# A change to a kernel

A Trainium2 kernel in raw Bass. Each change is traced through the code before it is run; then its result is given, and at the end why.

## The kernel

This version passes the check below. Parts that the changes do not touch are left out, as marked.

~~~python
from contextlib import ExitStack
import concourse.bass as bass
from concourse import mybir
F32 = mybir.dt.float32
BF16 = mybir.dt.bfloat16
ACT = mybir.ActivationFunctionType
ALU = mybir.AluOpType
AX_X = mybir.AxisListType.X
ds = bass.ds
P = 128
B = 8
H = W = 32
T = H * W
HALF = T // 2
NT = T // P
NH0 = 4
D0 = P // NH0
NH1 = P // 2
NHB = B * NH1
NE = 8
HG = 4
NG = NHB // HG
BN_EPS0 = 1e-5
LN_EPS = 1e-5
RMS_EPS = 1e-6
BN_EPS = 1e-3
SCALE0 = D0 ** -0.5
SCALE1 = 2 ** -0.5
GUARD = 60.0
BIG = 3.0e38
INC = 16
QS = 256
STEPS = T // QS
SUB = 8
TURN = 2 * STEPS * SUB
GK = W
RB = P // GK
L_MOVE = NH0
L_EXP = 9
L_SUM = 10
L_NORM = 23
L_PV = 24
L_OUT = L_PV + SUB
TAIL = L_OUT
STACK = 12
QROWS, KROWS = STACK + 3, STACK
UNITS = [(j, t) for j in range(NT) for t in range(j, NT)]
UPC = 3
CHUNKS = [UNITS[i:i + UPC] for i in range(0, len(UNITS), UPC)]
NC = len(CHUNKS)
CW = UPC * HG * P
PRING = 6
VW = 44
def runs(chunk, split_half):
    out = []
    for i, (j, t) in enumerate(chunk):
        if out and out[-1][1] == j and out[-1][2] + out[-1][3] == t and not (
                split_half and t == NT // 2):
            out[-1][3] += 1
        else:
            out.append([i, j, t, 1])
    return out
CHUNK_A = max(c for c, ch in enumerate(CHUNKS) if any(t < NT // 2 for _, t in ch))
PARAMS = ["L1_ffn_b1", "L1_ffn_g1", "L1_ffn_be1", "L1_ffn_m1", "L1_ffn_v1",
          "L1_ffn_b2", "L1_ffn_g2", "L1_ffn_be2", "L1_ffn_m2", "L1_ffn_v2"]
VECTORS = ["L0_conv_bn_gamma", "L0_conv_bn_beta", "L0_conv_bn_mean", "L0_conv_bn_var",
           "L0_conv_dw_w", "L0_conv_out_b"]
NPR = NE * len(PARAMS) + len(VECTORS)
def hybrid_kernel(nc, a, out):
    x_v = a["x"].rearrange("b c h w -> c b (h w)")
    out_v = out.rearrange("b c h w -> c b (h w)")
    parts0 = nc.dram_tensor("parts0", (B, 6, P, T), BF16, kind="Internal").ap()
    values0 = nc.dram_tensor("values0", (B, P, T), F32, kind="Internal").ap()
    qstack = nc.dram_tensor("qstack", (QROWS, NHB, T), BF16, kind="Internal").ap()
    kstack = nc.dram_tensor("kstack", (KROWS, NHB, T), BF16, kind="Internal").ap()
    attn1 = nc.dram_tensor("attn1", (NHB, 3, T), F32, kind="Internal").ap()
    with ExitStack() as ctx:
        def sb(name, shape, dt=F32):
            return ctx.enter_context(nc.sbuf_tensor(name, shape, dt))
        def sem(name):
            return ctx.enter_context(nc.semaphore(name))
        X = sb("X", [P, B, T])
        WT = sb("WT", [P, 8 * P])
# ... lines 84 to 86 left out
        PT = sb("PT", [P, NPR])
        CV = sb("CV", [P, 64])
# ... lines 89 to 91 left out
        bo = sb("bo", [NE, P])
        eps_c = sb("eps_c", [P, 5])
        sel = sb("sel", [P, NE, P])
        Yall = sb("Yall", [P, B, T])
# ... lines 96 to 98 left out
            def __init__(self, at=0):
                self.at = at
# ... lines 101 to 117 left out
        cut = Cut()
        WR = cut([8, P])
        PRr = cut([P])
        cut = Cut(8 * 1024)
# ... lines 122 to 125 left out
        cut = Cut()
# ... lines 127 to 130 left out
        RS = [cut([NH0, QS], BF16) for _ in range(2)]
# ... lines 132 to 139 left out
        cut = Cut()
# ... lines 141 to 154 left out
        cut = Cut(in_c)
        Qs = [Yall[:, 2 + 2 * k:4 + 2 * k, :].rearrange("p b t -> p (b t)").bitcast(BF16)
              .rearrange("p (h t) -> p h t", h=HG) for k in range(2)]
        Ks = [Yall[:, 6:8, :].rearrange("p b t -> p (b t)").bitcast(BF16).rearrange("p (h t) -> p h t", h=HG),
              cut([HG, T], BF16)]
        Vg = [cut([NT, VW]) for _ in range(2)]
        PR1 = [cut([CW]) for _ in range(PRING)]
        Oe = [Yall[:, 0, :], Yall[:, 1, :]]
        cut = Cut()
        exc = [cut([T]) for _ in range(2)]
        esq = cut([T])
        edev = cut([NT])
        edev_t = cut([P])
        num = [[cut([T]) for _ in range(2)] for _ in range(2)]
        den = [cut([T]) for _ in range(2)]
        rden = [cut([T]) for _ in range(2)]
        expand = cut([2, P])
        xsum = cut([T])
        cut = Cut(cut.at)
        W1, W2, Wo = [cut([NE, P]) for _ in range(3)]
        wB = cut([NE, T])
        wT = cut([T])
        lg = cut([NT, NE])
        lw = cut([NT, NE])
        lm = cut([NT])
        h1 = [cut([HALF]) for _ in range(2)]
        h2 = [cut([HALF]) for _ in range(2)]
        h2w = [cut([HALF]) for _ in range(2)]
        res = [cut([HALF]) for _ in range(2)]
        ps = ctx.enter_context(nc.psum_tensor("ps", [P, 8 * HALF], F32))
        def bank(k, n=1):
            return ps[:, k * HALF:(k + n) * HALF]
        c_scale0, c_bias0, c_wq, c_ck, c_t = 0, 1, 2, 4, 6
        c_A1, c_B1, c_A2, c_B2, c_sd = 8, 16, 24, 32, 40
        def cv(c, n=1):
            return CV[:, c:c + n]
        def param(name):
            if name in PARAMS:
                k = NE * PARAMS.index(name)
                return PT[:, k:k + NE]
            k = NE * len(PARAMS) + VECTORS.index(name)
            return PT[:, k:k + 1]
        def wt(what):
            k, n = {"q0": (0, P), "k0": (P, P), "v0": (2 * P, P), "out": (3 * P, P),
                    "qk1": (4 * P, 2 * P), "v1": (6 * P, P), "proj": (7 * P, P)}[what]
            return WT[:, k:k + n]
        w_loaded, ffn_w_loaded = sem("w_loaded"), sem("ffn_w_loaded")
# ... lines 202 to 220 left out
        c_stored = [sem("c_stored_low"), sem("c_stored_high")]
        ones_set, c_kept = sem("ones_set"), sem("c_kept")
        e_pe, e_dve, e_act = [sem(n) for n in ("e_pe", "e_dve", "e_act")]
        e_pe_next, e_dve_next, e_den = sem("e_pe_next"), sem("e_dve_next"), sem("e_den")
        e_sum = sem("e_sum")
        e_loaded, e_set = [sem("e_loaded_even"), sem("e_loaded_odd")], sem("e_set")
        d_init, d_init_k = sem("d_first_slot_set"), sem("d_more_slots_set")
        d_vinit = sem("d_value_slots_set")
        d_loaded = [sem("d_loaded_even"), sem("d_loaded_odd")]
        d_qk, d_exp, d_mask, d_pv = [sem(n) for n in ("d_scores", "d_exp", "d_mask", "d_pv")]
        d_v, d_ev = sem("d_values"), sem("d_copied_out")
        d_stored = [sem("d_stored_even"), sem("d_stored_odd")]
        f_mm, f_dve, f_exp, f_set = [sem(n) for n in ("f_mm", "f_dve", "f_exp", "f_set")]
        f_wbps, f_wbA, f_wbV = sem("f_wb_product"), sem("f_wb_copied_act"), sem("f_wb_copied_dve")
        g_h1, g_r1, g_h2, g_r2 = [sem(n) for n in ("g_h1", "g_relu1", "g_h2", "g_relu2")]
        g_w, g_y3, g_y, g_res = [sem(n) for n in ("g_weighted", "g_third", "g_sum", "g_res")]
        out_stored = [sem("out_stored_low"), sem("out_stored_high")]
        W_LOADS = 4 + len(PARAMS) + len(VECTORS) + 3
        FFN_LOADS = 5
        K_LOADS, Q_LOADS = 6, 6
        RS_LOADS = 3 * NH0
        NSTEP = B * STEPS
        C_STORES = 13
        MASKS = [2 * sum(j == t for j, t in ch) for ch in CHUNKS]
        def wait(eng, s, v):
            if isinstance(v, int) and v <= 0:
                return
            eng.wait_ge(s, v)
        def peeled(eng, n, body):
            body(0)
            with eng.Fori(1, n) as i:
                body(i)
        def turns(eng, body):
            body(0, range(TURN))
            with eng.Fori(1, B // 2) as i:
                body(i, range(TURN))
            body(B // 2, range(TAIL + 1))
        def in_range(i, k, lag):
            if not isinstance(i, int):
                return True
            return 0 <= i * TURN + k - lag < B // 2 * TURN
        def wait_moved(eng, i, st):
            if isinstance(i, int) and i * 2 * STEPS + st < 0:
                return
            eng.wait_ge(rs_loaded[st % 2], i * (STEPS * RS_LOADS * INC) + (st // 2 + 1) * (RS_LOADS * INC))
        class Steps:
            def __init__(self, s, names):
                self.s, self.names = s, names
            def after(self, eng, i, name):
                wait(eng, self.s, i * len(self.names) + self.names.index(name) + 1)
        def turn_parts(i):
            return i < B // 2, i > 0
        def turns_c(eng, body):
            for i in range(B // 2 + 1):
                body(i)
        two = (0, 1)
        five = range(5)
        CN = Steps(c_pe_next, ["z", "mean"])
        CX = Steps(c_dve_next, ["x"])
        CP = Steps(c_pe, ["var", "turn", "wide", "val"])
        CD = Steps(c_dve, ["xc", "rec", "xn"])
        CA = Steps(c_act, ["sq", "sd", "turned", "cv"])
        RP = Steps(r_pe, ["q", "k"])
        RD = Steps(r_dve, ["rq", "rk", "n0", "n1", "n2", "n3", "rest0", "rest1", "rest2", "rest3", "guard", "rest4"])
        RA = Steps(r_act, [f"s{k}" for k in range(4)] + ["sd0", "sd1", "abs0", "abs1"]
                   + [f"{n}{k}" for n in ("hi", "mid") for k in range(4)] + ["hi4", "mid4"])
        RG = Steps(r_pool, ["ss0", "ss1", "p0", "p1", "bound", "own"] + [f"lo{k}" for k in five])
        EN = Steps(e_pe_next, ["den", "z", "mean"])
        EX = Steps(e_dve_next, ["y", "x"])
        EP = Steps(e_pe, ["var", "turn", "wide"])
        ED = Steps(e_dve, ["xc", "rec", "xn"])
        ES = Steps(e_sum, ["sum"])
        EA = Steps(e_act, ["sq", "sd", "turned"])
        def hi_plane(k):
            return 3 * k
        def half(ap, th):
            return ap[:, th * HALF:(th + 1) * HALF]
        def flat(ap):
            return ap.rearrange("p n t -> p (n t)")
        block = ctx.enter_context(nc.Block())
        @block.sync
        def _(sp):
# ... lines 303 to 317 left out
            sp.dma_start(X[:, 2:B, :], x_v[:, 2:B, :]).then_inc(x_loaded_rest, INC)
            sp.dma_start(Wr[:, :], a["L1_ffn_Wr"]).then_inc(ffn_w_loaded, INC)
            sp.dma_start(bo[:, :], a["L1_ffn_bo"]).then_inc(ffn_w_loaded, INC)
            def store_parts(i):
                for par in range(2):
                    b = i * 2 + par
                    sp.wait_ge(a_lo, b * 2 + 2)
                    sp.dma_start(parts0[ds(b, 1)].rearrange("o k p t -> p (o k) t"), parts[par])\
                        .then_inc(a_stored[par], INC)
                    sp.dma_start(values0[ds(b, 1)].rearrange("o p t -> p (o t)"), v_out[par])\
                        .then_inc(a_stored[par], INC)
            with sp.Fori(0, B // 2 - 1) as i:
                store_parts(i)
            def load_k(b, par):
                for tile, kinds in ((K1, (3, 4, 3)), (K2, (5, 3, 4))):
                    for r, kind in enumerate(kinds):
                        src = parts0[ds(b, 1), kind].rearrange("o (n i) t -> i (o n) t", n=NH0)
                        sp.dma_start(tile[par][D0 * r:D0 * (r + 1), :, :], src).then_inc(k_loaded[par], INC)
            def load_q(b, th):
                for tile, kinds in ((Q1, (0, 0, 1)), (Q2, (0, 2, 1))):
                    for r, kind in reversed(list(enumerate(kinds))):
                        src = parts0[ds(b, 1), kind, :, th * HALF:(th + 1) * HALF]\
                            .rearrange("o (n i) t -> i (o n) t", n=NH0)
                        sp.dma_start(tile[th][D0 * r:D0 * (r + 1), :, :], src).then_inc(q_loaded[th], INC)
            def load_v(b, par):
                sp.dma_start(V0[par], values0[ds(b, 1)].rearrange("o p t -> p (o t)")).then_inc(v_loaded[par], INC)
            def feed(i, last=False):
                for st in range(2 * STEPS):
                    g = i * (2 * STEPS) + st
# ... lines 347 to 377 left out
            def store_stacks(i, th):
                RG.after(sp, i * 2 + th, "lo4")
                pl = planes[th]
                def rows(dram, r, k):
                    return dram[r:r + k, ds(i * P, P), th * HALF:(th + 1) * HALF].rearrange("r h t -> h r t")
                for d in range(2):
                    q, k, r = hi_plane(d), hi_plane(2 + d), 6 * d
                    sp.dma_start(rows(qstack, r, 3), pl[:, q:q + 1, :].to_broadcast([P, 3, HALF]))\
                        .then_inc(c_stored[th], INC)
                    sp.dma_start(rows(qstack, r + 3, 2), pl[:, q + 1:q + 2, :].to_broadcast([P, 2, HALF]))\
                        .then_inc(c_stored[th], INC)
                    sp.dma_start(rows(qstack, r + 5, 1), pl[:, q + 2:q + 3, :]).then_inc(c_stored[th], INC)
                    sp.dma_start(rows(kstack, r, 3), pl[:, k:k + 3, :]).then_inc(c_stored[th], INC)
                    sp.dma_start(rows(kstack, r + 3, 2), pl[:, k:k + 2, :]).then_inc(c_stored[th], INC)
                    sp.dma_start(rows(kstack, r + 5, 1), pl[:, k:k + 1, :]).then_inc(c_stored[th], INC)
                g = hi_plane(4)
                sp.dma_start(rows(qstack, STACK, 3), pl[:, g:g + 3, :]).then_inc(c_stored[th], INC)
            with sp.Fori(0, B // 2 - 1) as i:
                for th in range(2):
                    store_stacks(i, th)
            store_stacks(B // 2 - 1, 0)
            def load_group(g, par):
                sp.dma_start(Qs[par][0:QROWS, :, :], qstack[:, ds(g * HG, HG), :]).then_inc(d_loaded[par], INC)
                sp.dma_start(Ks[par][0:KROWS, :, :], kstack[:, ds(g * HG, HG), :]).then_inc(d_loaded[par], INC)
            def store_group(g, par):
                sp.wait_ge(d_ev, g * 2 + 2)
                for j in range(HG):
                    sp.dma_start(attn1[ds(g * HG + j, 1)].rearrange("o r t -> (o r) t"),
                                 Oe[par][32 * j:32 * j + 3, :]).then_inc(d_stored[par], INC)
            for th in range(2):
                sp.wait_ge(c_stored[th], (B // 2 - 1) * C_STORES * INC)
            sp.wait_ge(d_init, 1)
            sp.wait_ge(d_init_k, 1)
# ... lines 411 to 414 left out
            for th in range(2):
                sp.wait_ge(c_stored[th], B // 2 * C_STORES * INC)
            with sp.Fori(0, NG // 2 - 1) as i:
                for par in range(2):
                    g = i * 2 + par
                    sp.wait_ge(d_qk, g * NC + NC)
                    load_group(g + 2, par)
                    store_group(g, par)
            for par in range(2):
                store_group(NG - 2 + par, par)
            for par in range(2):
                sp.wait_ge(d_stored[par], NG // 2 * HG * INC)
            sp.wait_ge(d_pv, NG * NC)
            def load_pair(i, slot):
                if i > 1:
                    EN.after(sp, 2 * i - 3, "z")
                for par in range(2):
                    for d in range(2):
                        sp.dma_start(num[slot][par][d:P:2, :], attn1[ds((i * 2 + par) * NH1, NH1), d, :])\
                            .then_inc(e_loaded[slot], INC)
                sp.dma_start(den[slot], attn1[ds(i * P, P), 2, :]).then_inc(e_loaded[slot], INC)
            for i in range(B // 2):
                load_pair(i, i % 2)
                if i == 1:
                    for w, name in ((W1, "L1_ffn_W1"), (W2, "L1_ffn_W2"), (Wo, "L1_ffn_Wo")):
                        sp.dma_start(w, a[name].rearrange("e d h -> d e h")).then_inc(ffn_w_loaded, INC)
            with sp.Fori(0, B) as i:
                for th in range(2):
                    sp.wait_ge(g_res, i * 2 + th + 1)
                    sp.dma_start(out_v[:, ds(i, 1), th * HALF:(th + 1) * HALF].rearrange("p o t -> p (o t)"),
                                 res[th]).then_inc(out_stored[th], INC)
            for th in range(2):
                sp.wait_ge(out_stored[th], B * INC)
        @block.gpsimd
        def _(pool):
# ... lines 450 to 456 left out
            pool.affine_select(out=ident[:, :], in_=ident[:, :], compare_op=ALU.not_equal, fill=1.0, base=0,
                               pattern=[[-1, P]], channel_multiplier=1).then_inc(ident_set, 1)
            pool.affine_select(out=causal[:, :], in_=causal[:, :], compare_op=ALU.is_ge, fill=0.0, base=0,
                               pattern=[[1, P]], channel_multiplier=-1).then_inc(ident_set, 1)
            pool.memset(sel[0:NE, :, :], 0.0).then_inc(f_set, 1)
            pool.wait_ge(f_set, 1)
            pool.affine_select(out=sel[0:NE, :, :], in_=sel[0:NE, :, :], compare_op=ALU.not_equal, fill=1.0,
                               base=0, pattern=[[-1, NE], [0, P]], channel_multiplier=1).then_inc(f_set, 1)
            pool.wait_ge(f_set, 2)
            pool.wait_ge(ident_set, 4)
            made = [0]
            def constant(ins):
                made[0] += 1
                ins.then_inc(b_const, 1)
                pool.wait_ge(b_const, made[0])
# ... lines 472 to 494 left out
            def pool_b(i):
                for par in range(2):
                    g = i * 2 + par
                    pool.wait_ge(b_rmid, g + 1)
                    if par:
                        pool.wait_ge(rs_loaded[0], i * (RS_LOADS * INC) + RS_LOADS * INC)
                    else:
                        wait(pool, rs_loaded[1], i * (RS_LOADS * INC))
                    pool.tensor_tensor(rec_parts[:, 2, :], rec_rest, rec_parts[:, 1, :], ALU.subtract).then_inc(b_rlo, 1)
# ... lines 504 to 506 left out
            def pool_c(i):
                for par in range(2):
# ... lines 509 to 511 left out
                    if back:
                        for k in range(2):
                            RA.after(pool, m, f"s{2 * k + 1}")
                            pool.tensor_tensor(ss[k], ss[k], sqa[k], ALU.add).then_inc(r_pool, 1)
                        RD.after(pool, m, "n3")
                        pool.tensor_tensor(tmp[2], q0, k0, ALU.mult).then_inc(r_pool, 1)
                        pool.tensor_tensor(tmp[3], q1, k1, ALU.mult).then_inc(r_pool, 1)
                        RA.after(pool, m, "abs1")
                        pool.tensor_tensor(tmp[0], tmp[0], tmp[1], ALU.add).then_inc(r_pool, 1)
                        RG.after(pool, m, "p1")
                        pool.tensor_tensor(tmp[2], tmp[2], tmp[3], ALU.add).then_inc(r_pool, 1)
                    if back:
                        for k in range(5):
                            RA.after(pool, m, f"mid{k}")
                            r = hi_plane(k)
                            pool.tensor_tensor(planes[par][:, r + 2, :], rst[k], planes[par][:, r + 1, :],
                                               ALU.subtract).then_inc(r_pool, 1)
                    if n == B - 1:
                        CN.after(pool, B - 1, "z")
                        pool.memset(Qs[0], 0.0).then_inc(d_init, 1)
            turns_c(pool, pool_c)
            pool.wait_ge(d_vinit, 2)
            CA.after(pool, B - 1, "cv")
            def group_values(g, par):
                pool.tensor_copy(Vg[par][:, :, 0:3 * HG], V1[:, :, ds(g * (3 * HG), 3 * HG)]).then_inc(d_v, 1)
            def pool_d(i):
                for par in range(2):
                    g = i * 2 + par
                    wait(pool, d_pv, g * NC - NC)
                    group_values(g, par)
            peeled(pool, NG // 2, pool_d)
            pool.wait_ge(d_pv, NG * NC)
            pool.memset(expand, 0.0).then_inc(e_set, 1)
            pool.memset(xsum, 0.0).then_inc(e_set, 1)
            pool.wait_ge(e_set, 2)
            for par in range(2):
                e_v = expand[:, par, :].rearrange("p (h d) -> p h d", d=2)
                pool.affine_select(out=e_v, in_=e_v, compare_op=ALU.not_equal, fill=1.0, base=-NH1 * par,
                                   pattern=[[-1, NH1], [0, 2]], channel_multiplier=1).then_inc(e_set, 1)
        @block.scalar
        def _(act):
            act.wait_ge(w_turned, 1)
            w = bank(0, 2)
            act.activation(WT[:, 0:3 * P].rearrange("p (s n i) -> p n s i", s=3, n=NH0),
                           w[:, 0:3 * P].rearrange("p (n s i) -> p n s i", s=3, n=NH0), ACT.Copy).then_inc(w_copied, 1)
# ... lines 557 to 562 left out
            def act_a(i):
                for par in range(2):
                    b = i * 2 + par
                    wait(act, a_stored[par], i * (2 * INC))
                    for k in range(2):
                        act.wait_ge(a_mm, b * 3 + k + 1)
                        act.activation(parts[par][:, 3 * k, :], bank(2 * k, 2), ACT.Copy).then_inc(a_hi, 1)
                    act.wait_ge(a_mm, b * 3 + 3)
                    act.activation(v_out[par], bank(4, 2), ACT.Copy).then_inc(a_hi, 1)
                    for k in range(2):
                        act.wait_ge(a_rest, b * 2 + k + 1)
                        act.activation(parts[par][:, 3 * k + 1, :], rest0[k], ACT.Copy).then_inc(a_hi, 1)
# ... lines 575 to 579 left out
            def act_b(i, subs):
                for k in subs:
                    K = i * TURN + k
# ... lines 583 to 617 left out
            def act_c(i):
                for par in range(2):
# ... lines 620 to 651 left out
                    if back:
                        for k in range(2):
                            RD.after(act, m, f"n{k}")
                            act.activation(tmp[k], nrm[k], ACT.Abs, scale=cv(c_ck + k)).then_inc(r_act, 1)
                        wait(act, c_stored[par], (i - 1) * (C_STORES * INC))
                        for k in range(4):
                            RD.after(act, m, f"n{k}")
# ... lines 659 to 670 left out
            def act_d(i):
                for par in range(2):
                    for c in range(NC):
                        k = i * (2 * NC) + (par * NC + c)
                        s = (par * NC + c) % 2
                        act.wait_ge(d_qk, k + 1)
                        wait(act, d_pv, k - (PRING - 1))
                        act.activation(PR1[(par * NC + c) % PRING], bank(UPC * s, UPC), ACT.Exp).then_inc(d_exp, 1)
            peeled(act, NG // 2, act_d)
# ... lines 680 to 693 left out
                def relu2(k):
                    n, e = i * (2 * NE) + k, k % NE
                    act.wait_ge(g_h2, n + 1)
                    wait(act, g_w, n - 1)
                    act.activation(h2[k % 2], bank(2 + k % 2), ACT.Relu, bias=cv(c_B2 + e),
                                   scale=cv(c_A2 + e)).then_inc(g_r2, 1)
# ... lines 700 to 710 left out
        def _(pe):
# ... lines 712 to 736 left out
            def sums_of(i, k, K):
                if in_range(i, k, L_SUM):
                    c = (k - L_SUM) % TURN
                    kb, sl = c % SUB, c // SUB % 2
                    if kb == 0:
                        wait(pe, b_summed, i * (2 * STEPS) + (k - L_SUM) // SUB)
                    pe.wait_ge(b_exp, K * 2 + (2 - 2 * L_SUM))
                    for n in range(NH0):
                        mm = pe.matmul(bank(7)[GK * n:GK * (n + 1), 0:QS],
                                       window[:, GK - RB - RB * kb:2 * GK - RB - RB * kb], E0[sl][:, kb, n, :],
                                       start=kb == 0, stop=kb == SUB - 1, skip_group_check=True)
                    mm.then_inc(b_sum, 1)
            def pe_b(i, subs):
                for k in subs:
                    K = i * TURN + k
# ... lines 752 to 814 left out
            def image(ap, n, th):
                return ap[:, n, th * HALF:(th + 1) * HALF]
            def variance(squares, b, t_sem):
                for t in range(NT):
                    mm = pe.matmul(bank(b)[:, t:t + 1], squares[:, t * P:(t + 1) * P], mean_w[:, 0:1],
                                   start=True, stop=True)
                mm.then_inc(t_sem, 1)
            def widen(rows, b, t_sem):
                for t in range(NT):
                    mm = pe.matmul(bank(b, 2)[:, t * P:(t + 1) * P], sel[0:NT, t, :], rows[0:NT, :],
                                   start=True, stop=True)
                mm.then_inc(t_sem, 1)
            def project(n):
                CD.after(pe, n - 1, "xc")
                for th in range(2):
                    mm = pe.matmul(bank(th), wt("out"), image(Yall, n, th), start=True, stop=True)
                mm.then_inc(c_pe_next, 1)
            def mean_of(n):
                CX.after(pe, n, "x")
                for th in range(2):
                    mm = pe.matmul(bank(th), mean_w[:, :], image(X, n, th), start=True, stop=True)
                mm.then_inc(c_pe_next, 1)
            def queries_keys(m):
                RD.after(pe, m - 1, "n3")
                CD.after(pe, m // 2 * 2 + 1, "xn")
                pe.wait_ge(c_kept, m // 2 + 1)
                xns = [(half(xn[0], 0), xn_high)[m % 2], half(xn[1], m % 2)]
                for k in range(4):
                    for im in range(2):
                        mm = pe.matmul(bank(4 + k)[NH1 * im:NH1 * (im + 1), :],
                                       wt("qk1")[:, NH1 * k:NH1 * (k + 1)], xns[im], start=True, stop=True)
                    if k % 2:
                        mm.then_inc(r_pe, 1)
# ... lines 848 to 871 left out
            pe.wait_ge(b_out, NSTEP)
            pe.wait_ge(f_set, 2)
            project(0)
            mean_of(0)
            turns_c(pe, pe_c)
            RD.after(pe, B - 1, "n3")
            def scores1(i, par, c):
                if c == 0:
                    pe.wait_ge(d_loaded[par], i * (2 * INC) + 2 * INC)
                wait(pe, d_exp, i * (2 * NC) + (par * NC + c - 1))
                at = UPC * ((par * NC + c) % 2)
                for h in range(HG - 1):
# ... lines 884 to 891 left out
            def values1(i, par, c):
                g = i * 2 + par
                if MASKS[c]:
                    pe.wait_ge(d_mask, g * sum(MASKS) + sum(MASKS[:c + 1]))
                else:
                    pe.wait_ge(d_exp, g * NC + (c + 1))
                if c == 0:
                    pe.wait_ge(d_v, g + 1)
                    wait(pe, d_ev, g * 2 - 1)
                if c == 1:
                    wait(pe, d_ev, g * 2)
                pr = PR1[(par * NC + c) % PRING]
                for s, j, t, n in runs(CHUNKS[c], True):
                    high = t >= NT // 2
                    first = j == 0 and t in (0, NT // 2)
                    last = (j, t + n) in ((NT // 2 - 1, NT // 2), (NT - 1, NT))
                    o = bank(7 if high else 6)[:, (t - high * NT // 2) * P:(t + n - high * NT // 2) * P]
                    for h in range(HG):
                        if h < HG - 1:
                            rhs = pr[:, h * HALF + s * P:h * HALF + (s + n) * P]
                        else:
                            rhs = pr.rearrange("p (u c) -> p u c", u=UPC)[:, s:s + n, UPC * P:HG * P]
                        mm = pe.matmul(o[32 * h:32 * (h + 1), :], Vg[par][:, j, 3 * h:3 * h + 32], rhs,
                                       start=first, stop=last, skip_group_check=True)
                mm.then_inc(d_pv, 1)
            def pe_d(i, first=False, last=False):
                for k in range(2 * NC):
                    nk = k + 2
                    if nk < 2 * NC:
                        scores1(i, nk // NC, nk % NC)
                    elif not last:
                        scores1(i + 1, 0, nk - 2 * NC)
                    if k:
                        values1(i, (k - 1) // NC, (k - 1) % NC)
                    elif not first:
                        values1(i - 1, 1, NC - 1)
# ... lines 928 to 930 left out
            with pe.Fori(1, NG // 2 - 1) as i:
                pe_d(i)
            pe_d(NG // 2 - 1, last=True)
            values1(NG // 2 - 1, 1, NC - 1)
            pe.wait_ge(d_exp, NG * NC)
            pe.wait_ge(d_ev, 2 * NG)
            pe.wait_ge(e_set, 4)
            def divisors(n):
                par, slot = n % 2, n // 2 % 2
                pe.wait_ge(e_den, n // 2 + 1)
                EX.after(pe, n - 1, "y")
                for th in range(2):
                    mm = pe.matmul(bank(th), expand[:, par, :], half(rden[slot], th), start=True, stop=True)
                mm.then_inc(e_pe_next, 1)
            def attended(n):
                par, slot = n % 2, n // 2 % 2
                EX.after(pe, n, "y")
                EX.after(pe, n - 1, "x")
                for th in range(2):
                    mm = pe.matmul(bank(2 + th), wt("proj"), half(num[slot][par], th), start=True, stop=True)
                mm.then_inc(e_pe_next, 1)
            def attended_mean(n):
                EX.after(pe, n, "x")
                ED.after(pe, n - 1, "xc")
                for th in range(2):
                    mm = pe.matmul(bank(4 + th), mean_w[:, :], half(X[:, n, :], th), start=True, stop=True)
                mm.then_inc(e_pe_next, 1)
# ... lines 958 to 960 left out
            for n in range(B):
# ... lines 962 to 973 left out
                if n + 1 < B:
                    attended_mean(n + 1)
            pe.wait_ge(ffn_w_loaded, FFN_LOADS * INC)
            ES.after(pe, B - 1, "sum")
            for t in range(NT):
                mm = pe.matmul(bank(0)[:, t * NE:(t + 1) * NE], xsum[:, t * P:(t + 1) * P], Wr[:, :],
                               start=True, stop=True)
            mm.then_inc(f_mm, 1)
            pe.wait_ge(f_dve, 6)
            for t in range(NT):
                mm = pe.transpose(bank(2, 2)[0:NE, t * P:(t + 1) * P], lw[:, t, :], ident[:, :])
            mm.then_inc(f_mm, 1)
            pe.wait_ge(f_dve, 7)
            pe.wait_ge(f_set, 2)
            for e in range(NE):
                wait(pe, f_wbA if e % 2 == 0 else f_wbV, e // 2)
                for th in range(2):
                    mm = pe.matmul(bank(4 + 2 * (e % 2) + th), sel[0:NE, e, :], wT[0:NE, th * HALF:(th + 1) * HALF],
                                   start=True, stop=True)
                mm.then_inc(f_wbps, 1)
            pe.wait_ge(f_wbA, NE // 2)
            pe.wait_ge(f_wbV, NE // 2)
            def pe_f(i):
                def second(k):
                    n = i * (2 * NE) + k
                    pe.wait_ge(g_r1, n + 1)
                    wait(pe, g_r2, n - 1)
                    pe.matmul(bank(2 + k % 2), W2[:, k % NE, :], h1[k % 2], start=True, stop=True).then_inc(g_h2, 1)
                def third(k):
                    n, th, e = i * (2 * NE) + k, k // NE, k % NE
                    pe.wait_ge(g_w, n + 1)
                    if e == 0:
                        wait(pe, g_res, i * 2 + (th - 1))
                    pe.matmul(bank(4 + th), Wo[:, e, :], h2w[k % 2], start=e == 0, stop=False).then_inc(g_y3, 1)
                    if e == NE - 1:
                        pe.matmul(bank(4 + th), bo[:, :], wT[0:NE, th * HALF:(th + 1) * HALF],
                                  start=False, stop=True).then_inc(g_y, 1)
                for k in range(2 * NE):
                    n = i * (2 * NE) + k
                    wait(pe, g_r1, n - 1)
                    th = k // NE
                    pe.matmul(bank(k % 2), W1[:, k % NE, :],
                              Yall[:, ds(i, 1), th * HALF:(th + 1) * HALF].rearrange("p o t -> p (o t)"),
                              start=True, stop=True).then_inc(g_h1, 1)
                    if k >= 1:
                        second(k - 1)
                    if k >= 2:
                        third(k - 2)
                second(2 * NE - 1)
                third(2 * NE - 2)
                third(2 * NE - 1)
            peeled(pe, B, pe_f)
        @block.vector
        def _(dve):
            dve.wait_ge(w_turned, 2)
            dve.tensor_copy(PT[:, :], bank(2)[:, 0:NPR]).then_inc(param_step, 1)
            dve.wait_ge(param_step, 1)
            dve.tensor_scalar(cv(c_sd, NE), param("L1_ffn_v1"), BN_EPS, None, ALU.add).then_inc(param_step, 1)
            dve.tensor_scalar(cv(c_sd + NE, NE), param("L1_ffn_v2"), BN_EPS, None, ALU.add)
            dve.tensor_scalar(cv(c_sd + 2 * NE), param("L0_conv_bn_var"), BN_EPS0, None, ALU.add)\
                .then_inc(param_step, 1)
            step = [3]
            def chain(ins):
                step[0] += 1
                ins.then_inc(param_step, 1)
                dve.wait_ge(param_step, step[0])
# ... lines 1040 to 1056 left out
            def dve_a(i):
                for par in range(2):
                    b = i * 2 + par
                    wait(dve, a_mm, b * 3 - 3)
                    dve.tensor_scalar(xbn[par], X[:, ds(b, 1), :].rearrange("p o t -> p (o t)"), cv(c_scale0),
                                      cv(c_bias0), ALU.mult, ALU.add).then_inc(a_bn, 1)
                    for k in range(2):
                        dve.wait_ge(a_hi, b * 5 + (k + 1))
                        wait(dve, a_lo, b * 2 + (k - 1))
                        dve.tensor_tensor(rest0[k], bank(2 * k, 2), parts[par][:, 3 * k, :],
                                          ALU.subtract).then_inc(a_rest, 1)
# ... lines 1068 to 1072 left out
            def dve_b(i, subs):
                for k in subs:
                    K = i * TURN + k
# ... lines 1076 to 1098 left out
            def residual(n):
                CN.after(dve, n, "z")
                dve.scalar_tensor_tensor(X[:, n, :], bank(0, 2), param("L0_conv_out_b"), X[:, n, :],
                                         ALU.add, ALU.add).then_inc(c_dve_next, 1)
            def dve_c(i):
                for par in range(2):
# ... lines 1105 to 1139 left out
                    if back:
                        def rest(k):
                            RA.after(dve, m, f"hi{k}")
                            RG.after(dve, m - 1, f"lo{k}")
                            dve.tensor_tensor(rst[k], nrm[k], planes[par][:, hi_plane(k), :], ALU.subtract)\
                                .then_inc(r_dve, 1)
                        for k in range(4):
                            rest(k)
                        RG.after(dve, m, "own")
                        dve.scalar_tensor_tensor(guard, tmp[2], GUARD, tmp[0], ALU.add, ALU.min).then_inc(r_dve, 1)
                        rest(4)
            residual(0)
# ... lines 1152 to 1157 left out
            def copy_out(i, par, hh):
                g = i * 2 + par
                if hh == 0:
                    wait(dve, d_stored[par], i * (HG * INC))
                    dve.wait_ge(d_pv, g * NC + (CHUNK_A + 1))
                else:
                    dve.wait_ge(d_pv, g * NC + NC)
                dve.tensor_copy(half(Oe[par], hh), bank(6 + hh)).then_inc(d_ev, 1)
            def dve_d(i):
                for par in range(2):
                    for c in range(NC):
                        if MASKS[c]:
                            dve.wait_ge(d_exp, i * (2 * NC) + (par * NC + c + 1))
                            pr = PR1[(par * NC + c) % PRING]
                            for s, (j, t) in enumerate(CHUNKS[c]):
# ... lines 1173 to 1184 left out
                            copy_out(i, par, 0)
            peeled(dve, NG // 2, dve_d)
            copy_out(NG // 2 - 1, 1, 1)
            def summed(n):
                ED.after(dve, n, "xn")
                ES.after(dve, n - 1, "sum")
                dve.tensor_tensor(xsum, xsum, Yall[:, n, :], ALU.add).then_inc(e_sum, 1)
            def reciprocal_of(i):
                dve.wait_ge(e_loaded[i % 2], (i // 2 + 1) * 5 * INC)
                EN.after(dve, 2 * i - 3, "den")
                dve.reciprocal(rden[i % 2], den[i % 2]).then_inc(e_den, 1)
            def added(n):
                y = num[n // 2 % 2][n % 2]
                EN.after(dve, n, "den")
                dve.tensor_tensor(y, y, bank(0, 2), ALU.mult).then_inc(e_dve_next, 1)
                if n % 2 == 1 and n + 1 < B:
                    reciprocal_of(n // 2 + 1)
            def joined(n):
                EN.after(dve, n, "z")
                dve.tensor_tensor(X[:, n, :], X[:, n, :], bank(2, 2), ALU.add).then_inc(e_dve_next, 1)
            dve.wait_ge(e_set, 2)
            reciprocal_of(0)
            added(0)
            joined(0)
            for n in range(B):
                EN.after(dve, n, "mean")
                ED.after(dve, n - 2, "xn")
                dve.tensor_tensor(exc[n % 2], X[:, n, :], bank(4, 2), ALU.subtract).then_inc(e_dve, 1)
                if n + 1 < B:
                    added(n + 1)
                EA.after(dve, n, "sd")
                dve.reciprocal(edev, edev).then_inc(e_dve, 1)
                if n + 1 < B:
                    joined(n + 1)
                EP.after(dve, n, "wide")
                dve.tensor_tensor(Yall[:, n, :], exc[n % 2], bank(6, 2), ALU.mult).then_inc(e_dve, 1)
                if n:
                    summed(n - 1)
            summed(B - 1)
            def per_token(ap):
                return ap.rearrange("p (t o) -> p t o", o=1).to_broadcast([P, NT, NE])
            dve.wait_ge(f_mm, 1)
            dve.scalar_tensor_tensor(lg, bank(0)[:, 0:NT * NE].rearrange("p (t e) -> p t e", e=NE), 1.0 / B,
                                     br_b[:, :].rearrange("p (o e) -> p o e", o=1).to_broadcast([P, NT, NE]),
                                     ALU.mult, ALU.add).then_inc(f_dve, 1)
            dve.wait_ge(f_dve, 1)
            dve.reduce_max(lm, lg, AX_X).then_inc(f_dve, 1)
            dve.wait_ge(f_dve, 2)
            dve.tensor_tensor(lg, lg, per_token(lm), ALU.subtract).then_inc(f_dve, 1)
            dve.wait_ge(f_exp, 1)
            dve.reduce_sum(lm, lw, AX_X).then_inc(f_dve, 1)
            dve.wait_ge(f_dve, 4)
            dve.reciprocal(lm, lm).then_inc(f_dve, 1)
            dve.wait_ge(f_dve, 5)
            dve.tensor_tensor(lw, lw, per_token(lm), ALU.mult).then_inc(f_dve, 1)
            dve.wait_ge(f_mm, 2)
            dve.tensor_copy(wT[0:NE, :], bank(2, 2)[0:NE, :]).then_inc(f_dve, 1)
            for e in range(1, NE, 2):
                dve.wait_ge(f_wbps, e + 1)
                dve.tensor_copy(wB[:, e, :], bank(6, 2)).then_inc(f_wbV, 1)
            def dve_f(i):
                def result(th):
                    dve.wait_ge(g_y, i * 2 + (th + 1))
                    wait(dve, out_stored[th], i * INC)
                    dve.tensor_tensor(res[th], bank(4 + th),
                                      X[:, ds(i, 1), th * HALF:(th + 1) * HALF].rearrange("p o t -> p (o t)"),
                                      ALU.add).then_inc(g_res, 1)
                for k in range(2 * NE):
                    n, th, e = i * (2 * NE) + k, k // NE, k % NE
                    dve.wait_ge(g_r2, n + 1)
                    wait(dve, g_y3, n - 1)
                    dve.tensor_tensor(h2w[k % 2], h2[k % 2], half(wB[:, e, :], th), ALU.mult).then_inc(g_w, 1)
                    if k == NE + 2:
                        result(0)
                result(1)
# ... lines 1260 to 1262 left out
_INS = ["x"] + VECTORS[:5] + ["L0_conv_pw_w", "L0_conv_out_w", "L0_conv_out_b", "L1_attn_w_qkv", "L1_attn_w_proj",
        "L1_attn_qn_w", "L1_attn_kn_w", "L1_ffn_Wr", "L1_ffn_br", "L1_ffn_W1", "L1_ffn_W2", "L1_ffn_Wo",
        "L1_ffn_bo"] + PARAMS
def kernel(**inputs):
# ... lines 1267 to 1272 left out
    for name in _INS:
        a = _np.ascontiguousarray(inputs[name])
        arrays[f"in_{name}"] = a
        aps[name] = nc.dram_tensor(f"in_{name}", a.shape, _mybir.dt.from_np(a.dtype), kind="ExternalInput").ap()
    out = nc.dram_tensor("out_0", (B, P, H, W), _mybir.dt.float32, kind="ExternalOutput").ap()
# ... lines 1278 to 1281 left out
~~~

## The check

Each version is built for the chip and then run in the instruction-level simulator with its race detector on. The run must end, and the outputs must be finite and agree with the reference within bounds. A version can fail by a data race, a semaphore race, a deadlock, NaN or inf, wrong values, a read of memory that it has not written, or a refusal by the build. The simulator fills memory that was never written with NaN and refuses most reads of bytes that still belong to an earlier tile.

## Change 1, to the kernel above

~~~diff
--- before.py
+++ after.py
@@ -160,18 +160,19 @@
         Vg = [cut([NT, VW]) for _ in range(2)]
         PR1 = [cut([CW]) for _ in range(PRING)]
         Oe = [Yall[:, 0, :], Yall[:, 1, :]]
+        num = [[cut([T]) for _ in range(2)] for _ in range(2)]
+        den = [cut([T]) for _ in range(2)]
+        expand = cut([2, P])
+        W1, W2, Wo = [cut([NE, P]) for _ in range(3)]
         cut = Cut()
         exc = [cut([T]) for _ in range(2)]
         esq = cut([T])
         edev = cut([NT])
         edev_t = cut([P])
-        num = [[cut([T]) for _ in range(2)] for _ in range(2)]
-        den = [cut([T]) for _ in range(2)]
         rden = [cut([T]) for _ in range(2)]
-        expand = cut([2, P])
         xsum = cut([T])
         cut = Cut(cut.at)
-        W1, W2, Wo = [cut([NE, P]) for _ in range(3)]
+        bias_w = cut([T])
         wB = cut([NE, T])
         wT = cut([T])
         lg = cut([NT, NE])
@@ -232,8 +233,9 @@
         d_stored = [sem("d_stored_even"), sem("d_stored_odd")]
         f_mm, f_dve, f_exp, f_set = [sem(n) for n in ("f_mm", "f_dve", "f_exp", "f_set")]
         f_wbps, f_wbA, f_wbV = sem("f_wb_product"), sem("f_wb_copied_act"), sem("f_wb_copied_dve")
+        f_biased = sem("f_biased")
         g_h1, g_r1, g_h2, g_r2 = [sem(n) for n in ("g_h1", "g_relu1", "g_h2", "g_relu2")]
-        g_w, g_y3, g_y, g_res = [sem(n) for n in ("g_weighted", "g_third", "g_sum", "g_res")]
+        g_w, g_y3, g_res = [sem(n) for n in ("g_weighted", "g_third", "g_res")]
         out_stored = [sem("out_stored_low"), sem("out_stored_high")]
         W_LOADS = 4 + len(PARAMS) + len(VECTORS) + 3
         FFN_LOADS = 5
@@ -420,24 +422,27 @@
                     sp.wait_ge(d_qk, g * NC + NC)
                     load_group(g + 2, par)
                     store_group(g, par)
+            def load_pair(i, slot):
+                if i > 1:
+                    EN.after(sp, 2 * i - 3, "z")
+                for par in range(2):
+                    for d in range(2):
+                        sp.dma_start(num[slot][par][d:P:2, :], attn1[ds((i * 2 + par) * NH1, NH1), d, :])\
+                            .then_inc(e_loaded[slot], INC)
+                sp.dma_start(den[slot], attn1[ds(i * P, P), 2, :]).then_inc(e_loaded[slot], INC)
+            for par in range(2):
+                sp.wait_ge(d_stored[par], NG // 4 * HG * INC)
+            RG.after(sp, B - 1, "lo4")
+            for i in range(2):
+                load_pair(i, i)
+            for w, name in ((W1, "L1_ffn_W1"), (W2, "L1_ffn_W2"), (Wo, "L1_ffn_Wo")):
+                sp.dma_start(w, a[name].rearrange("e d h -> d e h")).then_inc(ffn_w_loaded, INC)
             for par in range(2):
                 store_group(NG - 2 + par, par)
             for par in range(2):
                 sp.wait_ge(d_stored[par], NG // 2 * HG * INC)
-            sp.wait_ge(d_pv, NG * NC)
-            def load_pair(i, slot):
-                if i > 1:
-                    EN.after(sp, 2 * i - 3, "z")
-                for par in range(2):
-                    for d in range(2):
-                        sp.dma_start(num[slot][par][d:P:2, :], attn1[ds((i * 2 + par) * NH1, NH1), d, :])\
-                            .then_inc(e_loaded[slot], INC)
-                sp.dma_start(den[slot], attn1[ds(i * P, P), 2, :]).then_inc(e_loaded[slot], INC)
-            for i in range(B // 2):
+            for i in range(2, B // 2):
                 load_pair(i, i % 2)
-                if i == 1:
-                    for w, name in ((W1, "L1_ffn_W1"), (W2, "L1_ffn_W2"), (Wo, "L1_ffn_Wo")):
-                        sp.dma_start(w, a[name].rearrange("e d h -> d e h")).then_inc(ffn_w_loaded, INC)
             with sp.Fori(0, B) as i:
                 for th in range(2):
                     sp.wait_ge(g_res, i * 2 + th + 1)
@@ -530,6 +535,14 @@
                         CN.after(pool, B - 1, "z")
                         pool.memset(Qs[0], 0.0).then_inc(d_init, 1)
             turns_c(pool, pool_c)
+            for th in range(2):
+                pool.wait_ge(c_stored[th], B // 2 * C_STORES * INC)
+            pool.memset(expand, 0.0).then_inc(e_set, 1)
+            pool.wait_ge(e_set, 1)
+            for par in range(2):
+                e_v = expand[:, par, :].rearrange("p (h d) -> p h d", d=2)
+                pool.affine_select(out=e_v, in_=e_v, compare_op=ALU.not_equal, fill=1.0, base=-NH1 * par,
+                                   pattern=[[-1, NH1], [0, 2]], channel_multiplier=1).then_inc(e_set, 1)
             pool.wait_ge(d_vinit, 2)
             CA.after(pool, B - 1, "cv")
             def group_values(g, par):
@@ -540,14 +553,10 @@
                     wait(pool, d_pv, g * NC - NC)
                     group_values(g, par)
             peeled(pool, NG // 2, pool_d)
-            pool.wait_ge(d_pv, NG * NC)
-            pool.memset(expand, 0.0).then_inc(e_set, 1)
-            pool.memset(xsum, 0.0).then_inc(e_set, 1)
-            pool.wait_ge(e_set, 2)
-            for par in range(2):
-                e_v = expand[:, par, :].rearrange("p (h d) -> p h d", d=2)
-                pool.affine_select(out=e_v, in_=e_v, compare_op=ALU.not_equal, fill=1.0, base=-NH1 * par,
-                                   pattern=[[-1, NH1], [0, 2]], channel_multiplier=1).then_inc(e_set, 1)
+            pool.wait_ge(f_dve, 8)
+            with pool.Fori(0, B) as i:
+                xi = X[:, ds(i, 1), :].rearrange("p o t -> p (o t)")
+                pool.tensor_tensor(xi, xi, bias_w, ALU.add).then_inc(f_biased, 1)
         @block.scalar
         def _(act):
             act.wait_ge(w_turned, 1)
@@ -934,7 +943,7 @@
             values1(NG // 2 - 1, 1, NC - 1)
             pe.wait_ge(d_exp, NG * NC)
             pe.wait_ge(d_ev, 2 * NG)
-            pe.wait_ge(e_set, 4)
+            pe.wait_ge(e_set, 3)
             def divisors(n):
                 par, slot = n % 2, n // 2 % 2
                 pe.wait_ge(e_den, n // 2 + 1)
@@ -984,7 +993,9 @@
                 mm = pe.transpose(bank(2, 2)[0:NE, t * P:(t + 1) * P], lw[:, t, :], ident[:, :])
             mm.then_inc(f_mm, 1)
             pe.wait_ge(f_dve, 7)
-            pe.wait_ge(f_set, 2)
+            for th in range(2):
+                mm = pe.matmul(bank(2 + th), bo[:, :], wT[0:NE, th * HALF:(th + 1) * HALF], start=True, stop=True)
+            mm.then_inc(f_mm, 1)
             for e in range(NE):
                 wait(pe, f_wbA if e % 2 == 0 else f_wbV, e // 2)
                 for th in range(2):
@@ -993,6 +1004,7 @@
                 mm.then_inc(f_wbps, 1)
             pe.wait_ge(f_wbA, NE // 2)
             pe.wait_ge(f_wbV, NE // 2)
+            pe.wait_ge(f_dve, 8)
             def pe_f(i):
                 def second(k):
                     n = i * (2 * NE) + k
@@ -1004,10 +1016,7 @@
                     pe.wait_ge(g_w, n + 1)
                     if e == 0:
                         wait(pe, g_res, i * 2 + (th - 1))
-                    pe.matmul(bank(4 + th), Wo[:, e, :], h2w[k % 2], start=e == 0, stop=False).then_inc(g_y3, 1)
-                    if e == NE - 1:
-                        pe.matmul(bank(4 + th), bo[:, :], wT[0:NE, th * HALF:(th + 1) * HALF],
-                                  start=False, stop=True).then_inc(g_y, 1)
+                    pe.matmul(bank(4 + th), Wo[:, e, :], h2w[k % 2], start=e == 0, stop=e == NE - 1).then_inc(g_y3, 1)
                 for k in range(2 * NE):
                     n = i * (2 * NE) + k
                     wait(pe, g_r1, n - 1)
@@ -1188,7 +1197,10 @@
             def summed(n):
                 ED.after(dve, n, "xn")
                 ES.after(dve, n - 1, "sum")
-                dve.tensor_tensor(xsum, xsum, Yall[:, n, :], ALU.add).then_inc(e_sum, 1)
+                if n == 0:
+                    dve.tensor_copy(xsum, Yall[:, n, :]).then_inc(e_sum, 1)
+                else:
+                    dve.tensor_tensor(xsum, xsum, Yall[:, n, :], ALU.add).then_inc(e_sum, 1)
             def reciprocal_of(i):
                 dve.wait_ge(e_loaded[i % 2], (i // 2 + 1) * 5 * INC)
                 EN.after(dve, 2 * i - 3, "den")
@@ -1202,7 +1214,6 @@
             def joined(n):
                 EN.after(dve, n, "z")
                 dve.tensor_tensor(X[:, n, :], X[:, n, :], bank(2, 2), ALU.add).then_inc(e_dve_next, 1)
-            dve.wait_ge(e_set, 2)
             reciprocal_of(0)
             added(0)
             joined(0)
@@ -1239,12 +1250,15 @@
             dve.tensor_tensor(lw, lw, per_token(lm), ALU.mult).then_inc(f_dve, 1)
             dve.wait_ge(f_mm, 2)
             dve.tensor_copy(wT[0:NE, :], bank(2, 2)[0:NE, :]).then_inc(f_dve, 1)
+            dve.wait_ge(f_mm, 3)
+            dve.tensor_copy(bias_w, bank(2, 2)).then_inc(f_dve, 1)
             for e in range(1, NE, 2):
                 dve.wait_ge(f_wbps, e + 1)
                 dve.tensor_copy(wB[:, e, :], bank(6, 2)).then_inc(f_wbV, 1)
             def dve_f(i):
                 def result(th):
-                    dve.wait_ge(g_y, i * 2 + (th + 1))
+                    dve.wait_ge(g_y3, (i * 2 + (th + 1)) * NE)
+                    dve.wait_ge(f_biased, i + 1)
                     wait(dve, out_stored[th], i * INC)
                     dve.tensor_tensor(res[th], bank(4 + th),
                                       X[:, ds(i, 1), th * HALF:(th + 1) * HALF].rearrange("p o t -> p (o t)"),
~~~

### Trace

**Step 1. Hunks in order.**
- Arena: `num`, `den`, `expand`, `W1/W2/Wo` move from the E-phase cut to the attention cut, after `PR1` and `Oe`. `bias_w` is new, after `xsum`.
- Semaphores: `f_biased` appears and `g_y` goes.
- Sync: `load_pair(0)`, `load_pair(1)` and the three W loads now precede the last two `store_group` calls. `sp.wait_ge(d_pv, NG * NC)` is gone. Pairs 2 and 3 stay after the full `d_stored` wait.
- Pool: `expand` is built after `turns_c`, the `xsum` memset goes, and a final loop adds `bias_w` into `X`.
- PE: `e_set` 4 becomes 3; a `bo` product goes to banks 2 and 3; `f_set` wait is removed; `f_dve` 8 is waited; the per-image `bo` matmul goes.
- DVE: `xsum` starts by a copy; `e_set` wait is removed; `bias_w` is copied; `result` waits `g_y3` and `f_biased`.

**Step 2. Space and overlap.** In the attention cut, 16 KiB of `num`, 8 of `den`, 1 of `expand` and 12 of weights are added behind 8 KiB of `Ks[1]`, 2.75 of `Vg` and 36 of `PR1`. The E cut falls to about 81 KiB. `in_c` and the arena size are left out, so neither the total nor the overlap of `wB`/`h1` with `num`/`W1` can be formed. `V1` (read by `group_values` through phase D) alone appears to need about 48 KiB below the attention buffers, which would put `num` well above 81 KiB. Nothing printed shows a clash.

**Step 3. Early pair loads: is the DRAM data there?** NG = 128, with 64 groups per parity. The wait is `NG // 4 * HG * INC` = 32·4·16 = 2048 per parity, which covers groups 0 to 63, heads 0 to 255. `load_pair(0)` reads heads 0–127 and `load_pair(1)` reads 128–255. Could later stores fill the count? `copy_out` waits `d_stored[par], i * (HG * INC)` before it refills `Oe[par]`, and `store_group` waits `d_ev`, so stores of one parity do not overtake each other. The data is there.

**Step 4. Early loads: are the destination bytes free?** Sync has already waited all `c_stored`, then `RG.after(sp, B - 1, "lo4")`, and `d_qk` for groups up to 125. Phase C's planes and rests are finished. Pool likewise waits all `c_stored` before `memset(expand)`. The last high store is issued in left-out lines 411–414, whose printed predecessors are `d_init` and `d_init_k`; `d_init` is set inside `pool_c`. No printed cycle forms.

**Step 5. `expand` counts.** One memset and two selects make `e_set` 3, matching PE's wait. Pool waits 1 before the selects, which the Q7 cores need, as the Trainium skill's GPSIMD engine page says that consecutive Pool instructions are no barrier between cores.

**Step 6. Removed waits before the DVE's E phase.** The removed `dve.wait_ge(e_set, 2)` implied `d_pv` = NG·NC = 1536. The DVE still runs `copy_out(NG // 2 - 1, 1, 1)`, which waits `d_pv` for 127·12+12 = 1536. PE has then waited, through `d_v`, for Pool's last read of `V1`, so `rden`, `exc` and `xsum` may take over the old bytes. That part closes.

**Step 7. The other thing that the old order carried.** Before, every `load_pair` came after `sp.wait_ge(d_stored[par], NG // 2 * HG * INC)`. So `dve.wait_ge(e_loaded[i % 2], ...)` in `reciprocal_of(0)` also told the DVE that all stores out of `Oe` had finished. `Oe = [Yall[:, 0, :], Yall[:, 1, :]]`, and phase E writes `Yall[:, n, :]`. Now does anything hold the DVE's writes at n = 0 and n = 1 until the last stores have read their bytes?

The readers: `store_group(126, 0)` waits `d_ev` 254, then issues four DMAs from `Yall[32j:32j+3, 0, :]`. `store_group(127, 1)` waits `d_ev` 256, then reads `Yall[..., 1, :]`. Completion brings `d_stored` to 4096 on each parity.

The writer: `dve.tensor_tensor(Yall[:, n, :], exc[n % 2], bank(6, 2), ALU.mult)`.
- n = 0 comes after `reciprocal_of(0)`, which waits `e_loaded[0]` 80. Those five DMAs are issued before the last stores.
- `added(0)`, `joined(0)`, `EN` mean, `added(1)` and `EP.after(dve, 0, "wide")` follow. `added(1)` calls `reciprocal_of(1)`, which waits `e_loaded[1]` 80, also filled by early loads.
- n = 1 adds `added(2)`, whose data is pair 1.
- The last `d_stored` wait of the DVE is in `copy_out` for i = 63: 63·64 = 4032, which covers groups up to 124 and 125 only.
- PE's printed gate is `d_ev` 2·NG, a count that the DVE itself makes before the stores finish.

The first wait that follows the complete stores is `reciprocal_of(2)` (`e_loaded[0]` 160), inside `added(3)` at n = 2, after both writes. So nothing printed orders the DMA reads of `Yall[:, 0]` and `Yall[:, 1]` before the DVE overwrites them. Left-out ACT and PE lines of phase E are unchanged by the diff; no `d_stored` wait is printed there, and the old order gave them no need for one.

**Step 8. Could the queue order serve?** The early loads and the late stores share the Sync queue, but the loads are first, so their completion says nothing of the stores. The Trainium skill's DMA page makes the completion semaphore the ordering that an author has. Time between store and overwrite is likely several microseconds, so values may come out right, but the accesses remain unordered.

**Step 9. `xsum` copy.** `summed(0)` writes all of `xsum` before `summed(1)`; `ES.after(n - 1)` orders them. The copy is the first write, so the missing memset does no harm.

**Step 10. Router and bias.** `f_dve` runs 1 lg, 2 max, 3 subtract, 4 sum, 5 reciprocal, 6 scale, 7 `wT`, 8 `bias_w`. PE writes banks 2 and 3 after 7, when the transposes have been copied out. `f_mm` 3 gates the copy and `f_dve` 8 gates `pe_f`, which reuses bank 2. `bo` and `wT[0:NE]` both have eight partitions from 0. The removed `f_set` wait stands earlier in PE, before `project(0)`.

**Step 11. Pool's bias loop.** `X` and `bias_w` are SBUF tensors, legal for GpSimd. `f_dve` 8 follows the DVE's and PE's phase-E uses of `X`. `result` waits `f_biased, i + 1`: 1 at i = 0 and 8 at i = 7.

**Step 12. `g_y3` counts.** Each half issues NE = 8 third products. Waits are 8 and 16 at i = 0, 64 and 72 at i = 4 (72 and 80), and 120 and 128 at i = 7. Correction for the middle trip: i = 4 gives (8+1)·8 = 72 and 80. `result(0)` at k = 10 needs products already enabled by `g_w` 8, so no cycle arises, and `stop=e == NE - 1` ends each group.

**Step 13. Weighing.** The counts, the PSUM reuse and the arithmetic close. One fault stands, on every schedule as a missing order: the last `Oe` stores against phase E's writes of images 0 and 1. The arena layout remains unseen. The forecast is a data race report on `Yall`.

Verdict before the run: it fails with a data race (chance of passing: 9 in 100).

### Result

The version failed with a data race.

~~~text
RaceCondition: Single-core race (core 0)
WRITE(Yall) without proper synchronization with prior op READ(Yall) that updates d_stored_even to 4048, but this WRITE only waited on d_stored_even >= 4032. The prior op is SDMA packets on HWDGE queue of SP (qSPDynamicHW) engines 0,1,2 (#1456 on engine 0).
Prior Instruction I-1020 :  SP DMACopy wait:S[d_copied_out]>=254 out=[dt.float32@attn1_set+1548288:[[1024, 3], [1, 1024]]] in=[dt.float32@Yall_set:[[8192, 3], [1, 1024]]] queue=qSPDynamicHW mode=Copy oob_is_err=True cce_op=AluOpType.bypass single_packet=False ant_dge_precooked=True  update:S[d_stored_even]+=16
Current Instruction I-13272 : DVE TensorTensor wait:S[e_pe]>=3 out=[dt.float32@Yall_set:[[8192, 128], [1, 1024]]] in=[dt.float32@arena_set:[[34048, 128], [1, 1024]], dt.float32@ps_set+3072:[[4096, 128], [1, 1024]]] op=AluOpType.mult  update:S[e_dve]++1
~~~

## Trying a fix

Step 7 found this fault. Offset 1548288 is row 504, head 0 of group 126; its store raises `d_stored_even` to 4048, while the DVE holds only 4032 and writes image 0 at `e_pe` 3. The DVE needs the full 4096 of each parity before writing images 0 and 1; waiting there leaves the early loads early.

~~~diff
--- before.py
+++ after.py
@@ -1229,4 +1229,6 @@
                     joined(n + 1)
                 EP.after(dve, n, "wide")
+                if n < 2:
+                    dve.wait_ge(d_stored[n], NG // 2 * HG * INC)
                 dve.tensor_tensor(Yall[:, n, :], exc[n % 2], bank(6, 2), ALU.mult).then_inc(e_dve, 1)
                 if n:
~~~

Each parity makes 64·4·16 = 4096 increments, so the two waits end when every read of `Oe[0]` and `Oe[1]` has landed. Sync issues the last stores without waiting for phase E, so no cycle forms. The later bias path and `g_y3` counts close on paper. The remaining risk is a fault hidden behind this one, likely in the arena: the phase-E cut is about 81 KiB, and where `num` starts rests on left-out lines. Chance of passing: 88 in 100.

The patched version passed the check.

The patched version passes, so the check finds no race left on either image; it was not run on a chip. The patch cures the fault: each wait stands just before the write of its own parity's bytes and asks for the full count. The early pair and weight loads stay. The added waits hold the DVE at its writes of images 0 and 1, together with whatever depends on those writes, until the stores are complete.

## Why change 1 failed

The rule that decides the case is the Trainium skill's DMA page: the completion semaphore is the ordering that an author has. Before the change, the Sync queue waited for all stores ahead of any `load_pair`, so the `e_loaded` wait in `reciprocal_of(0)` also protected `Oe`. On a chip a late store could read normalised values and put them in `attn1`; whether timing allows it was not run.

The trace in hindsight. The forecast was right. Step 7 decided it: it found the lost implication, the 4032 bound and `reciprocal_of(2)` as the first later wait.

Step 12's "64 and 72 at i = 4" is false: (i·2 + 1)·8 and (i·2 + 2)·8 give 72 and 80, as its own correction says.

Step 5's count is right, but its reason is not. The GPSIMD page's hazard is a read of partitions that a different core wrote. The memset and both selects here cover `expand` from partition 0, so each core works on the same 16 partitions in all three, and that hazard does not arise.

Step 2 left the arena overlap open, and step 4 rested on left-out lines 411–414. The patched version adds only the `d_stored` waits and passes, which settles both for this check. The message settles the doubt in step 7 about unprinted ACT and PE lines: the write had waited for no more than 4032. Step 8's guess of several microseconds was not run. No second fault was named.

To carry over. When loads are moved ahead of stores on a queue, list what the old load-completion wait also proved, and check that every later writer of the stores' source buffer is still ordered after the stores' full completion count, by its own wait or through a chain of other waits.
